# A change to a kernel

A Trainium2 kernel in raw Bass. Each change is traced through the code before it is run; then its result is given, and at the end why.

## The inputs

From the reference program:

~~~python
kernel_name = 'mk_gnn_ffn_d1_gnn_r8_a1a64c'
~~~

The reference program's inputs, by name, type and shape:

~~~text
x: float32 [12500, 256]
src: int32 [212500]
dst: int32 [212500]
edge_attr_32: float32 [212500, 32]
L0_gnn_W_down: float32 [64, 256]
L0_gnn_b_down: float32 [64]
L0_gnn_W_time: float32 [64, 32]
L0_gnn_b_time: float32 [64]
L0_gnn_W_fusion: float32 [64, 128]
L0_gnn_b_fusion: float32 [64]
L0_gnn_W_up: float32 [256, 64]
L0_gnn_b_up: float32 [256]
L0_ffn_sW1: float32 [256, 256]
L0_ffn_sb1: float32 [256]
L0_ffn_sW2: float32 [256, 128]
L0_ffn_sb2: float32 [128]
L0_ffn_sW3: float32 [128, 256]
L0_ffn_sb3: float32 [256]
L0_ffn_eW1: float32 [4, 256, 128]
L0_ffn_eb1: float32 [4, 128]
L0_ffn_eW2: float32 [4, 128, 64]
L0_ffn_eb2: float32 [4, 64]
L0_ffn_eW3: float32 [4, 64, 256]
L0_ffn_eb3: float32 [4, 256]
L0_ffn_gW: float32 [256, 4]
L0_ffn_gb: float32 [4]
~~~

## The kernel

This version passes the check below. Parts that the changes do not touch are left out, as marked.

~~~python
from contextlib import ExitStack
import concourse.bass as bass
import numpy as np
from concourse import mybir
P = 128
class Steps:
    def __init__(self):
        self.value_of = {}
        self.counts = {}
        self.queues = {}
    def engine(self, name, own_sem):
        queue = []
        self.queues[name] = queue
        def do(emit, needs=(), mark=None, sem=None):
            at = own_sem if sem is None else sem
            by = 1 if sem is None else 16
            signalled = mark is not None
            if signalled:
                self.counts[at] = self.counts.get(at, 0) + by
                assert mark not in self.value_of, mark
                self.value_of[mark] = (at, self.counts[at])
            queue.append((needs, emit, at if signalled else None, by))
        return do
    def emit(self, name, engine):
        seen = {}
        for needs, emit, sem, by in self.queues[name]:
            for need in needs:
                at, value = self.value_of[need]
                if seen.get(at, 0) < value:
                    engine.wait_ge(at, value)
                    seen[at] = value
            ins = emit(engine)
            if sem is not None:
                ins.then_inc(sem, by)
def weight_columns(d, a, ed, sh1, sh2, e, h1, h2, out):
    k = d // P
    return {
        "wd": (P, (k, a)), "wt": (ed + 1, (a,)), "wf_node": (a, (a,)), "wf_time": (a, (a,)), "wu": (a + 1, (d,)),
        "w1": (P, (k, sh1)), "w2": (P, (k, sh2)), "w3": (P, (out,)), "we1": (P, (e, k, h1)), "we2": (P, (e, h2)),
        "we3": (P, (e // 2, out)), "b3": (9 * (e + 1), (out,)), "b3_part": (9 * (e + 1), (3,)), "spread": (9 * (e + 1), (e // 2, P)), "wg": (P, (k, e)), "bg": (P, (e,)),
        "b_d": (a, (1,)), "b_f": (a, (1,)), "b_1": (P, (k,)), "b_2": (P, (1,)), "b_e1": (P, (e,)), "b_e2": (P, (e // 2,)),
    }
def gnn_ffn(nc, x, src_t, attr_t, weights, dims, out):
    f32, bf16, i32 = mybir.dt.float32, mybir.dt.bfloat16, mybir.dt.int32
    ALU, ACT, AX = mybir.AluOpType, mybir.ActivationFunctionType, mybir.AxisListType
    N, D = x.shape
    ET = src_t.shape[1]
    D, A, ED, SH1, SH2, E_, H1, H2, OUT = dims
    NT = -(-N // P)
    TG = 5
    EG = ET // TG
    assert TG * NT <= 512 and ET % TG == 0
    LG = 3
    NL = -(-EG // LG)
    R = 2
    CH = R * P
    SH = CH.bit_length() - 1
    CL = 8
    SHARES = (45, 35, 20)
    cuts = [0]
    for share in SHARES[:-1]:
        cuts.append(cuts[-1] + max(LG, EG * share // 100 // LG * LG))
    cuts.append(EG)
    parts = [(cuts[k], cuts[k + 1]) for k in range(len(SHARES))]
    part_of = [k for k, (g0, g1) in enumerate(parts) for _ in range(g0, g1)]
    loads = [-(-((g1 - g0) * TG * P // CH + NT) // CL) for g0, g1 in parts]
    n_ch = [n * CL for n in loads]
    offs_at = [sum(n_ch[:k]) for k in range(len(parts))]
    PT = max(g1 - g0 for g0, g1 in parts) * TG
    ONE, MID, LOW, LO, ROW = A, A + 1, 2 * A + 1, 3 * A + 1, 3 * A + 2
    SW = A + 1
    Z = 64
    TN = 4
    NG = -(-NT // TN)
    K = D // P
    assert (A, D, H1, H2, E_, SH1, SH2, OUT) == (64, 256, 128, 64, 4, 256, 128, 256)
    EPS = 1e-5
    nt = [min(TN, NT - TN * g) for g in range(NG)]
    rows = [[min(P, N - (TN * g + t) * P) for t in range(nt[g])] for g in range(NG)]
    tables = [nc.dram_tensor(f"table{k}", (n * CH, ROW), bf16, kind="Internal").ap() for k, n in enumerate(n_ch)]
    fused_dram = nc.dram_tensor("fused_node", (NG * A, TN * P), f32, kind="Internal").ap()
    x_ln = nc.dram_tensor("x_ln", (NG * P, TN * D), f32, kind="Internal").ap()
    with ExitStack() as ctx:
        def sb(name, shape, dt):
            return ctx.enter_context(nc.sbuf_tensor(name, shape, dt))
        def sem(name):
            return ctx.enter_context(nc.semaphore(name))
        s_pe, s_dve, s_act, s_pool = sem("s_pe"), sem("s_dve"), sem("s_act"), sem("s_pool")
        s_w, s_src, s_zero_tail, s_zero_ends = sem("s_w"), sem("s_src"), sem("s_zero_tail"), sem("s_zero_ends")
        NA, NP, NTB = 3, 6, 3
        s_attr = [sem(f"s_attr{i}") for i in range(NA)]
        s_scatter = [sem(f"s_scatter{i}") for i in range(NP)]
        s_fused = [sem(f"s_fused{i}") for i in range(2)]
        s_fused_in = [sem(f"s_fused_in{i}") for i in range(2)]
        s_table = [sem(f"s_table{i}") for i in range(NTB)]
        s_x = [sem(f"s_x{i}") for i in range(2)]
        s_xln = [sem(f"s_xln{i}") for i in range(2)]
        s_xln_in = [sem(f"s_xln_in{i}") for i in range(2)]
        s_out = [sem(f"s_out{i}") for i in range(2)]
        w_all = sb("w_all", list(weights.shape), f32)
        views, at = {}, 0
        for name, (used, shape) in weight_columns(*dims).items():
            free = int(np.prod(shape))
            v = w_all[0:used, at:at + free]
            at += free
            if len(shape) > 1:
                names = "abc"[:len(shape)]
                v = v.rearrange(f"p ({' '.join(names)}) -> p {' '.join(names)}", **dict(zip(names[1:], shape[1:])))
            views[name] = v
# ... lines 110 to 116 left out
        S = 9 * (E_ + 1)
# ... lines 118 to 126 left out
        before = sb("before", [P, P], bf16)
        notbefore = sb("notbefore", [P, P], bf16)
        ones_bf = sb("ones_bf", [P, P], bf16)
        ones = sb("ones", [P, P], f32)
        eps_col = sb("eps_col", [P, 1], f32)
        first_rank = sb("first_rank", [P, E_], f32)
        sums_all = sb("sums", [P, max(NT * SW, Z * ROW // 2)], f32)
        sums = sums_all[:, 0:NT * SW]
        offs = sb("offs", [1, sum(n_ch)], i32)
        ARENA = 39000
        arena = sb("arena", [P, ARENA], f32)
        top = [0]
        def carve(shape, dt, partitions=P):
# ... lines 140 to 144 left out
            if dt != f32:
                a = a.bitcast(dt)[:, 0:free]
            if len(shape) == 1:
                return a
            names = "abcd"[:len(shape)]
            return a.rearrange(f"p ({' '.join(names)}) -> p {' '.join(names)}",
                               **dict(zip(names[1:], shape[1:])))
# ... lines 152 to 155 left out
        b3_sum = carve([OUT], f32, S)
        src_i = carve([ET], i32)
        hi = carve([ET], bf16)
        lo = carve([ET], bf16)
        thr = carve([NT], f32)
        ge_count = carve([NT + 1], f32)
        tot = carve([NT + 1], f32)
        n_i = carve([NT], i32)
# ... lines 164 to 167 left out
        last_chunk = carve([NT], f32)
        zeros_row = carve([NT], f32)
        base = [carve([NT], f32) for _ in parts]
        chunk_col = carve([2], f32)
        zero_idx = carve([CH // Z], i32)
        iota_chunk = carve([max(n_ch)], f32)
        started = carve([max(n_ch)], bf16)
        attr = [carve([LG * TG * P], f32, ED + 1) for _ in range(NA)]
        pay = [carve([TG, ROW], bf16) for _ in range(NP)]
        pos = [carve([TG], i32) for _ in range(NP)]
        onehot = [carve([TG, NT], bf16) for _ in range(2)]
        picked = carve([TG, NT], f32)
# ... lines 180 to 182 left out
        tab_lo = [carve([CL, R], bf16) for _ in range(2)]
        sums_odd = carve([NT * SW], f32)
        junk_v = [carve([PT], bf16) for _ in range(3)]
        junk_a = [carve([PT], bf16) for _ in range(3)]
        shared_from = top[0]
        hi_i = carve([ET], i32)
        lo_i = carve([ET], i32)
        used_0 = top[0]
        top[0] = shared_from
# ... lines 192 to 240 left out
        w5_t = carve([TN * P], bf16, S)
        o = [carve([TN, D], f32) for _ in range(2)]
        assert max(used_1, top[0]) <= ARENA, (used_1, top[0])
        bank = [ctx.enter_context(nc.psum_tensor(f"bank{i}", [P, 512], f32)) for i in range(8)]
        steps = Steps()
        sp = steps.engine("sp", None)
        pe = steps.engine("pe", s_pe)
        dve = steps.engine("dve", s_dve)
        act = steps.engine("act", s_act)
        pool = steps.engine("pool", s_pool)
        def b3d(a, n, m):
            return a.unsqueeze(2).to_broadcast([a.shape[0], n, m])
        def b3r(a, n, m):
            return a.unsqueeze(1).to_broadcast([a.shape[0], n, m])
        sp(lambda e: e.dma_start(src_i, src_t), mark="src", sem=s_src)
        sp(lambda e: e.dma_start(w_all[:], weights), mark="weights", sem=s_w)
        def load_attr(n):
            first, m = n * LG, min(LG, EG - n * LG)
            needs = [("feat", (n - NA) * LG + LG - 1)] if n >= NA else ["attr_ones"]
            sp(lambda e: e.dma_start(attr[n % NA][0:ED, 0:m * TG * P],
                                     attr_t[:, first * TG * P:(first + m) * TG * P]),
               needs, ("attr", n), s_attr[n % NA])
        dve(lambda e: e.memset(sums_all[:], 0.0), mark="zeros")
        for a in attr:
            dve(lambda e, a=a: e.memset(a[ED:ED + 1, :], 1.0), mark=("attr_ones_", id(a)))
        dve(lambda e: e.memset(ones_bf[:], 1.0), mark="attr_ones")
        dve(lambda e: e.memset(ones[:], 1.0))
        dve(lambda e: e.memset(eps_col[:], EPS))
        dve(lambda e: e.memset(zeros_row, 0.0))
        dve(lambda e: e.memset(ge_count[:, NT:NT + 1], 0.0))
        dve(lambda e: e.memset(sums_odd, 0.0))
        for q in pay:
            dve(lambda e, q=q: e.memset(q[:, :, ONE:ONE + 1], 1.0))
        pool(lambda e: e.iota(iota_row[:], pattern=[[1, P]], base=0, channel_multiplier=0,
                              allow_small_or_imprecise_dtypes=True))
        pool(lambda e: e.iota(iota_bf[:], pattern=[[1, P]], base=0, channel_multiplier=0,
                              allow_small_or_imprecise_dtypes=True))
        pool(lambda e: e.iota(iota_col[:], pattern=[[0, 1]], base=0, channel_multiplier=1,
                              allow_small_or_imprecise_dtypes=True))
        pool(lambda e: e.iota(first_rank[:], pattern=[[-1, E_]], base=E_, channel_multiplier=0,
                              allow_small_or_imprecise_dtypes=True))
        pool(lambda e: e.iota(iota_chunk, pattern=[[1, max(n_ch)]], base=0, channel_multiplier=0,
                              allow_small_or_imprecise_dtypes=True), mark="iota")
        dve(lambda e: e.tensor_scalar(thr, iota_row[:, 0:NT], -1.0, 0.5, ALU.mult, ALU.add), ["iota"], "thr")
        dve(lambda e: e.tensor_copy(iota_wide[:], b3d(iota_bf[:], P, CL * R)))
        dve(lambda e: e.tensor_scalar(before[:], iota_row[:], iota_col[:, 0:1], None, ALU.is_gt))
        dve(lambda e: e.tensor_scalar(notbefore[:], iota_row[:], iota_col[:, 0:1], None, ALU.is_le))
        dve(lambda e: e.tensor_scalar(ident[:], iota_row[:], iota_col[:, 0:1], None, ALU.is_equal), mark="const")
        zsrc = sums_all[:].bitcast(bf16)
        for k, (g0, g1) in enumerate(parts):
            for r0 in range((g1 - g0) * TG * P, n_ch[k] * CH, P * Z):
                m = min(P * Z, n_ch[k] * CH - r0)
                q, left = m // Z, m % Z
                for c0, cn, w in ((r0, q, Z), (r0 + q * Z, 1, left)):
                    if cn and w:
                        sp(lambda e, k=k, c0=c0, cn=cn, w=w: e.dma_start(
                            tables[k][c0:c0 + cn * w, :].rearrange("(p r) c -> p (r c)", r=w), zsrc[0:cn, 0:w * ROW]),
                           ["zeros"], ("tail", k, c0), s_zero_tail)
                        steps.value_of["tail"] = steps.value_of[("tail", k, c0)]
        for n in range(min(NA, NL)):
            load_attr(n)
        dve(lambda e: e.tensor_scalar(hi_i, src_i, 7, None, ALU.arith_shift_right), ["src"], "hi_i")
        dve(lambda e: e.tensor_copy(hi, hi_i), ["hi_i"], "hi")
        dve(lambda e: e.tensor_scalar(lo_i, src_i, 127, None, ALU.bitwise_and), (), "lo_i")
        dve(lambda e: e.tensor_copy(lo, lo_i), ["lo_i"], "lo")
        def tiles_of(k):
            return hi[:, parts[k][0] * TG:parts[k][1] * TG], (parts[k][1] - parts[k][0]) * TG
        def sign_count(k, c):
            h, n = tiles_of(k)
            act(lambda e: e.activation(junk_a[c % 3][:, 0:n], h, ACT.Sign, bias=thr[:, c:c + 1], accum_out=ge_count[:, c:c + 1]),
                ["hi", "thr"] + ([("sign", k, c - 3)] if c > 3 else []) + ([("tot_ps", k - 1)] if k else []), ("sign", k, c))
        def compare_count(k, c, first):
            h, n = tiles_of(k)
            dve(lambda e: e.tensor_scalar(junk_v[c % 3][:, 0:n], h, float(c), None, ALU.is_ge, ALU.add, accum_out=ge_count[:, c:c + 1]),
                ["hi"] + ([("ge", k, c - 3)] if c >= first + 3 else []), ("ge", k, c))
        def sizes(k, split):
            n = tiles_of(k)[1]
            ps = bank[6]
            dve(lambda e: e.memset(ge_count[:, 0:1], float(n)), [("tot_ps", k - 1)] if k else [], ("ge_all", k))
            dve(lambda e: e.tensor_scalar(ge_count[:, 1:split], ge_count[:, 1:split], float(n), 0.5, ALU.add, ALU.mult),
                [("sign", k, split - 1)], ("ge_count", k))
            pe(lambda e: e.matmul(ps[:, 0:NT + 1], ones[:], ge_count, start=True, stop=True),
               [("ge_count", k), "const"] + last_read[6] + ([("ge", k, NT - 1)] if split < NT else []), ("tot_ps", k))
            dve(lambda e: e.tensor_copy(tot, ps[:, 0:NT + 1]), [("tot_ps", k)], ("tot", k))
            dve(lambda e: e.tensor_tensor(n_i, tot[:, 0:NT], tot[:, 1:NT + 1], ALU.subtract), [("tot", k)], ("n_i", k))
            dve(lambda e: e.tensor_scalar(c_i, n_i, SH, None, ALU.arith_shift_right), [("n_i", k)], ("c_i", k))
            dve(lambda e: e.tensor_scalar(n_chunks, c_i, 1.0, None, ALU.add), [("c_i", k)], ("n_chunks", k))
            dve(lambda e: e.tensor_tensor_scan(end_chunk, n_chunks, zeros_row, 0.0, ALU.add, ALU.add), [("n_chunks", k)], ("end_chunk", k))
            dve(lambda e: e.tensor_tensor(first_chunk, end_chunk, n_chunks, ALU.subtract), [("end_chunk", k)], ("first_chunk", k))
            dve(lambda e: e.tensor_scalar(last_chunk, end_chunk, -1.0, None, ALU.add), (), ("last_chunk", k))
            dve(lambda e: e.tensor_scalar(base[k], first_chunk, float(CH), None, ALU.mult), [("first_chunk", k)], ("base", k))
            pe(lambda e: e.matmul(ps[0:NT, 128:129], first_chunk[0:1, :], ones[0:1, 0:1], start=True, stop=True), [("first_chunk", k), ("tot", k)])
            pe(lambda e: e.matmul(ps[0:NT, 129:130], last_chunk[0:1, :], ones[0:1, 0:1], start=True, stop=True), [("last_chunk", k)], ("chunk_ps", k))
            dve(lambda e: e.tensor_copy(chunk_col[0:NT, :], ps[0:NT, 128:130]), [("chunk_ps", k)], ("chunk_col", k))
            last_read[6] = [("chunk_col", k)]
            for r in range(CH // Z):
                dve(lambda e, r=r: e.tensor_scalar(zero_idx[0:NT, r:r + 1], chunk_col[0:NT, 1:2], float(CH // Z), float(r), ALU.mult, ALU.add),
                    [("chunk_col", k)] + ([("ends", k - 1)] if k else []), ("zero_idx", k, r))
            zrows = tables[k].rearrange("(n r) c -> n (r c)", r=Z)
            for r in range(CH // Z):
                pool(lambda e, r=r: e.indirect_dma_start(
                    out=zrows, out_offset=bass.IndirectOffsetOnAxis(ap=zero_idx[0:NT, r:r + 1], axis=0),
                    in_=zsrc[0:NT, 0:Z * ROW], in_offset=None, bounds_check=n_ch[k] * CH // Z - 1, oob_is_err=False),
                     [("zero_idx", k, r), "tail"], ("ends", k) if r == CH // Z - 1 else ("end", k, r), s_zero_ends)
            dve(lambda e: e.tensor_scalar(started[0:NT, 0:n_ch[k]], iota_chunk[0:NT, 0:n_ch[k]], chunk_col[0:NT, 0:1], None, ALU.is_ge),
                [("chunk_col", k)], ("started", k))
            for i, c0 in enumerate(range(0, n_ch[k], 512)):
                w = min(512, n_ch[k] - c0)
                b = bank[7 - i % 2][0:1, 0:w]
                pe(lambda e, c0=c0, w=w, b=b: e.matmul(b, ones_bf[0:NT, 0:1], started[0:NT, c0:c0 + w], start=True, stop=True),
                   [("started", k)] + last_read[7 - i % 2], ("offs_ps", k, i))
                dve(lambda e, k=k, c0=c0, w=w, b=b: e.tensor_scalar(offs[0:1, offs_at[k] + c0:offs_at[k] + c0 + w], b, -1.0, float(SW), ALU.add, ALU.mult),
                    [("offs_ps", k, i)], ("offs", k, i))
                last_read[7 - i % 2] = [("offs", k, i)]
            steps.value_of[("sized", k)] = steps.value_of[("offs", k, (n_ch[k] - 1) // 512)]
        last_read = {6: [], 7: []}
        split = 1 + (NT - 1) * 50 // 100
        for c in range(1, split):
            sign_count(0, c)
        for c in range(split, NT):
            compare_count(0, c, split)
        sizes(0, split)
        places = bank[0][:, 0:TG * NT]
        places3 = places.rearrange("p (j b) -> p j b", j=TG)
        def feat_ps(g):
            return bank[1 + g % 2][:, 0:TG * A].rearrange("p (j a) -> p j a", j=TG)
        def free(g):
            return [("scattered", g - NP)] if g >= NP else []
        def bucket_onehot(g):
            dve(lambda e: e.tensor_tensor(onehot[g % 2], b3r(iota_bf[:, 0:NT], TG, NT), b3d(hi[:, g * TG:(g + 1) * TG], TG, NT), ALU.is_equal),
                [("counted", g - 2)] if g >= 2 else ["hi"], ("onehot", g))
        def features(g):
            for j in range(TG):
                t = (g % LG) * TG + j
                pe(lambda e, j=j, t=t: e.matmul(feat_ps(g)[:, j, :], attr[g // LG % NA][:, t * P:(t + 1) * P], wt, start=True, stop=True),
                   [("attr", g // LG), "weights", ("sized", 0)] + ([("rest", g - 2)] if g >= 2 else []), ("feat", g) if j == TG - 1 else None)
        def find_places(g):
            hot_g = onehot[g % 2]
            k = part_of[g]
            if g == parts[k][0]:
                pe(lambda e: e.matmul(places, ones[0:1, :], b3r(base[k][0:1, :], TG, NT), start=True, stop=True, skip_group_check=True),
                   [("base", k)] + ([("picked", g - 1)] if g else []), ("placed", k))
            pe(lambda e: e.matmul(places, before[:], hot_g.rearrange("p j b -> p (j b)"), start=False, stop=True, skip_group_check=True), [("onehot", g), "const"])
            for i in range(TG - 1):
                pe(lambda e, i=i: e.matmul(places3[:, i + 1:TG, :], ones_bf[:], b3r(hot_g[:, i, :], TG - 1 - i, NT), start=False, stop=True, skip_group_check=True),
                   (), ("places", g) if i == TG - 2 else None)
            dve(lambda e: e.tensor_tensor(picked, places3, hot_g, ALU.mult), [("places", g)] + ([("pos", g - 1)] if g else []), ("picked", g))
            def reduce_places(e):
                with nc.allow_low_precision(reason="one whole number below 2^24 and zeros: exact"):
                    return e.tensor_reduce(pos[g % NP], picked, AX.X, ALU.add)
            dve(reduce_places, [("picked", g)] + free(g), ("pos", g))
        def count_group(g):
            hot_g = onehot[g % 2]
            pe(lambda e: e.matmul(places, notbefore[:], hot_g.rearrange("p j b -> p (j b)"), start=False, stop=True, skip_group_check=True), [("picked", g)])
            for i in range(1, TG):
                pe(lambda e, i=i: e.matmul(places3[:, 0:i, :], ones_bf[:], b3r(hot_g[:, i, :], i, NT), start=False, stop=True, skip_group_check=True),
                   (), ("counted", g) if i == TG - 1 else None)
        def part_high(g):
            q = pay[g % NP]
            act(lambda e: e.activation(q[:, :, 0:A], feat_ps(g), ACT.Relu), [("feat", g)] + free(g), ("high", g))
            act(lambda e: e.activation(q[:, :, LO], lo[:, g * TG:(g + 1) * TG], ACT.Copy), ["lo"], ("lo", g))
            dve(lambda e: e.scalar_tensor_tensor(rest[g % 2], feat_ps(g), 0.0, q[:, :, 0:A], ALU.max, ALU.subtract),
                [("high", g)] + ([("low", g - 2)] if g >= 2 else []), ("rest", g))
        def part_mid(g):
            act(lambda e: e.activation(pay[g % NP][:, :, MID:MID + A], rest[g % 2], ACT.Copy), [("rest", g)], ("mid", g))
        def part_low(g):
            q = pay[g % NP]
            dve(lambda e: e.tensor_tensor(q[:, :, LOW:LOW + A], rest[g % 2], q[:, :, MID:MID + A], ALU.subtract),
                [("mid", g)], ("low", g))
        def scatter(g):
            q = g % NP
            k = part_of[g]
            for j in range(TG):
                pool(lambda e, j=j: e.indirect_dma_start(
                    out=tables[k], out_offset=bass.IndirectOffsetOnAxis(ap=pos[q][:, j:j + 1], axis=0),
                    in_=pay[q][:, j, :], in_offset=None, bounds_check=n_ch[k] * CH - 1, oob_is_err=False),
                     [("low", g), ("pos", g), ("lo", g), ("ends", k)],
                     ("scattered", g) if j == TG - 1 else ("scattering", g, j), s_scatter[q])
        edge_stages = [(2, count_group), (0, bucket_onehot), (1, find_places), (0, features), (3, part_low), (1, part_high),
                       (2, part_mid), (3, scatter)]
        BEHIND = max(lag for lag, _ in edge_stages)
        def node_first(a):
            n, w = nt[a], nt[a] * P
            xg, xb = xa[a % 2], x[a * TN * P:min((a + 1) * TN * P, N), :]
            def load():
                full = sum(r == P for r in rows[a])
                needs = [("xn_a", a - 2), ("xs_a", a - 2)] if a >= 2 else ["lo"]
                if full:
                    sp(lambda e: e.dma_start(xg[:, 0:full, :], xb[0:full * P, :].rearrange("(t p) d -> p t d", p=P)), needs, ("x_full", a), s_x[a % 2])
                if full < n:
                    sp(lambda e: e.dma_start(xg[0:rows[a][-1], full, :], xb[full * P:, :]), needs, ("x_part", a), s_x[a % 2])
                steps.value_of[("x", a)] = steps.value_of[("x_part" if full < n else "x_full", a)]
            def stats():
                for t in range(n):
                    dve(lambda e, t=t: e.bn_stats(stat_a[:, t, :], xg[:, t, :]), [("x", a)], ("stat_a", a, t))
                for t in range(n):
                    dve(lambda e, t=t: e.bn_aggr(mv_a[:, t, :], stat_a[:, t, :]), [("stat_a", a, t)] + ([("xn_a", a - 1)] if a else []), ("mv_a", a, t))
            def root():
                act(lambda e: e.activation(sd_a[:, 0:n], mv_a[:, 0:n, 1], ACT.Sqrt, bias=eps_col[:]), [("mv_a", a, n - 1)], ("sd_a", a))
            def normed():
                dve(lambda e: e.reciprocal(rs_a[:, 0:n], sd_a[:, 0:n]), [("sd_a", a)], ("rs_a", a))
                for t in range(n):
                    dve(lambda e, t=t: e.tensor_scalar(xn_a[:, t, :], xg[:, t, :], mv_a[:, t, 0:1], rs_a[:, t:t + 1], ALU.subtract, ALU.mult),
                        [("rs_a", a)] + ([("xt_ps", a - 1), ("xs_a", a - 1)] if a else []), ("xn_a", a) if t == n - 1 else None)
                dve(lambda e: e.tensor_tensor(xs_a[:, 0:n, :], xg[:, 0:n, :], xn_a[:, 0:n, :], ALU.add),
                    [("xn_a", a)] + ([("x_ln", a - 1)] if a else []), ("xs_a", a))
                sp(lambda e: e.dma_start(x_ln[a * P:(a + 1) * P, 0:n * D], xs_a[:, 0:n, :].rearrange("p t d -> p (t d)")),
                   [("xs_a", a)], ("x_ln", a), s_xln[a % 2])
            def transposes():
                for k in range(K):
                    for t in range(n):
                        pe(lambda e, k=k, t=t: e.transpose(bank[3 + k][:, t * P:(t + 1) * P], xn_a[:, t, k * P:(k + 1) * P], ident[:]),
                           [("xn_a", a)] + ([("xt_a", a - 1)] if a else []), ("xt_ps", a) if (k, t) == (K - 1, n - 1) else None)
            def evacuate():
                for k in range(K):
                    act(lambda e, k=k: e.activation(xt_a[:, k, 0:w], bank[3 + k][:, 0:w], ACT.Copy),
                        [("xt_ps", a)], ("xt_a", a) if k == K - 1 else None)
            def down():
                for k in range(K):
                    pe(lambda e, k=k: e.matmul(bank[5][0:A, 0:w], wd[:, k, :], xt_a[:, k, 0:w], start=k == 0, stop=k == K - 1),
                       [("xt_a", a)] + ([("fused_a", a - 1)] if a else []), ("down", a) if k == K - 1 else None)
            def down_relu():
                act(lambda e: e.activation(nf_a[:, 0:w], bank[5][0:A, 0:w], ACT.Relu, bias=b_d), [("down", a)], ("nf_a", a))
            def fuse():
                pe(lambda e: e.matmul(bank[5][0:A, 0:w], wf_node, nf_a[:, 0:w], start=True, stop=True), [("nf_a", a)], ("fuse", a))
            def keep():
                act(lambda e: e.activation(fused_a[a % 2][:, 0:w], bank[5][0:A, 0:w], ACT.Identity, bias=b_f),
                    [("fuse", a)] + ([("fused_kept", a - 2)] if a >= 2 else []), ("fused_a", a))
            def store():
                sp(lambda e: e.dma_start(fused_dram[a * A:(a + 1) * A, 0:w], fused_a[a % 2][:, 0:w]), [("fused_a", a)], ("fused_kept", a), s_fused[a % 2])
            return [load, lambda: None, stats, root, normed, transposes, evacuate, down, down_relu, fuse, keep, store]
        period = max(EG // (NG + 1), 1)
        at_group = {}
        for a in range(NG):
            for k, step in enumerate(node_first(a)):
                at_group.setdefault(a * max(period, 11) + k, []).append(step)
        room = max(1, parts[0][1] - 2 * NP - 4)
        per = -(-(NT - 1) * (len(parts) - 1) // room)
        at = NP
        for k in range(1, len(parts)):
            for c in range(1, NT, per):
                at_group.setdefault(at, []).append(lambda k=k, c=c: [sign_count(k, x_) for x_ in range(c, min(c + per, NT))])
                at += 1
            at_group.setdefault(at, []).append(lambda k=k: sizes(k, NT))
        all_zeroed = [("ends", len(parts) - 1)]
        def split_b3():
            dve(lambda e: e.tensor_copy(spread_bf[:], views["spread"]), ["weights"])
            dve(lambda e: e.tensor_copy(b3_high, b3), (), "b3_high")
            dve(lambda e: e.tensor_tensor(b3_rest, b3, b3_high, ALU.subtract), ["b3_high"], "b3_rest")
            dve(lambda e: e.tensor_copy(b3_mid, b3_rest), ["b3_rest"], "b3_mid")
            dve(lambda e: e.tensor_tensor(b3_low, b3_rest, b3_mid, ALU.subtract), ["b3_mid"], "b3_low")
            dve(lambda e: e.tensor_scalar(b3_sum, b3_high, b3_part[:, 0:1], None, ALU.mult), ["b3_high"], "b3_sum1")
            dve(lambda e: e.scalar_tensor_tensor(b3_sum, b3_mid, b3_part[:, 1:2], b3_sum, ALU.mult, ALU.add), ["b3_sum1", "b3_mid"], "b3_sum2")
            dve(lambda e: e.scalar_tensor_tensor(b3_bf[:], b3_low, b3_part[:, 2:3], b3_sum, ALU.mult, ALU.add), ["b3_sum2", "b3_low"], "b3_bf")
        at_group.setdefault(NP, []).append(split_b3)
        regs = []
        hots = [0]
        def sum_steps(k):
            t0 = sum(loads[:k])
            banks = [6, 7] if k < len(parts) - 1 else [3, 4, 5, 6, 7]
            done = [("scattered", g) for g in range(max(0, parts[k][1] - NP), parts[k][1])]
            def load(n):
                t = t0 + n
                sp(lambda e: e.dma_start(tab[t % NTB], tables[k][n * CL * CH:(n + 1) * CL * CH, :].rearrange("(c p r) w -> p c r w", p=P, r=R)),
                   ([("sum_ps", t - NTB)] if t >= NTB else []) + (done if n == 0 else []), ("tab", t), s_table[t % NTB])
            def make_hot(n):
                t = t0 + n
                two = t % 2
                dve(lambda e: e.tensor_copy(tab_lo[two], tab[t % NTB][:, :, :, LO]), [("tab", t)] + ([("hot", t - 2)] if t >= 2 else []), ("tab_lo", t))
                dve(lambda e: e.tensor_tensor(hot[two], iota_wide[:], b3r(tab_lo[two].rearrange("p c r -> p (c r)"), P, CL * R), ALU.is_equal),
                    [("tab_lo", t)] + ([("sum_ps", t - 2)] if t >= 2 else []), ("hot", t))
            def ps_of(n, c):
                h = 2 * n + c // 4
                return bank[banks[h % len(banks)]][:, (c % 4) * SW:(c % 4 + 1) * SW], banks[h % len(banks)]
            def add_up(n):
                t = t0 + n
                for c in range(CL):
                    ps, b = ps_of(n, c)
                    needs = [("hot", t)] + (last_read[b] if c % 4 == 0 else [])
                    for i, (r, c0, w) in enumerate([(r, c0, w) for r in range(R) for c0, w in ((0, SW), (MID, A), (LOW, A))]):
                        pe(lambda e, c=c, ps=ps, i=i, r=r, c0=c0, w=w: e.matmul(ps[:, 0:w], hot[t % 2][:, :, c * R + r], tab[t % NTB][:, c, r, c0:c0 + w],
                                                                                start=i == 0, stop=i == 3 * R - 1),
                           needs, (("sum_ps", t) if c == CL - 1 else ("sum_ps4", t)) if (c % 4, i) == (3, 3 * R - 1) else None)
                    if c % 4 == 3:
                        last_read[b] = [("added", t, c)]
            def add_in(n):
                t = t0 + n
                at_of = [None] * CL
                for c in range(CL):
                    def emit(e, c=c):
                        if not regs:
                            regs.extend(e.alloc_register(f"column{i}") for i in range(CL))
                        if c == 0:
                            e.reg_load(regs, offs[0:1, t * CL:(t + 1) * CL])
                            at_of[:] = [e.snap(r, min_val=0, max_val=(NT - 1) * SW) for r in regs]
                        d = (sums, sums_odd)[c % 2][:, bass.ds(at_of[c], SW)]
                        return e.tensor_tensor(d, d, ps_of(n, c)[0], ALU.add)
                    before_it = [("added", t, c - 2)] if c >= 2 else ([("added", t - 1, CL - 2 + c)] if t else [])
                    dve(emit, [("sum_ps4", t) if c < 4 else ("sum_ps", t), ("sized", k)] + all_zeroed + before_it, ("added", t, c))
            return load, make_hot, add_up, add_in
        def sum_turns(k):
            load, make_hot, add_up, add_in = sum_steps(k)
            n_loads = loads[k]
            def before_products(n):
                if n == -1:
                    for m in range(min(NTB - 1, n_loads)):
                        load(m)
                if 0 <= n and n + NTB - 1 < n_loads:
                    load(n + NTB - 1)
                if n >= 1:
                    add_in(n - 1)
                if n + 1 < n_loads:
                    make_hot(n + 1)
            def products(n):
                if 0 <= n < n_loads:
                    add_up(n)
            return [(lambda n=n: before_products(n), lambda n=n: products(n)) for n in range(-1, n_loads + 1)]
        first_in_group, last_in_group = {}, {}
        for k in range(len(parts) - 1):
            g0, g1 = parts[k + 1]
            start = g0 + BEHIND + NP + 2
            turns = sum_turns(k)
            stop = g1 + BEHIND
            for i, (dve_half, pe_half) in enumerate(turns):
                g = start + i * (stop - start) // len(turns)
                first_in_group.setdefault(g, []).append(dve_half)
                last_in_group.setdefault(g, []).append(pe_half)
        for g in range(max(EG + BEHIND, max(at_group) + 1)):
            for step in first_in_group.get(g, []):
                step()
            for lag, stage in edge_stages:
                if 0 <= g - lag < EG:
                    stage(g - lag)
            if g % LG == 0 and g and g // LG + NA - 1 < NL:
                load_attr(g // LG + NA - 1)
            for step in at_group.get(g, []) + last_in_group.get(g, []):
                step()
        for b in (3, 4, 5):
            last_read[b] = [("fused_a", NG - 1), ("xt_a", NG - 1)]
        for dve_half, pe_half in sum_turns(len(parts) - 1):
            dve_half()
            pe_half()
        last = sum(loads) - 1
        dve(lambda e: e.tensor_tensor(sums, sums, sums_odd, ALU.add), [("added", last, CL - 1), ("added", last, CL - 2)], "summed")
        summed = "summed"
        first_half_done = [(name, a) for a in range(max(0, NG - 2), NG) for name in ("x_ln", "fused_kept")]
        BX, BO, BH, BS, BG = (0, 1), (2, 3), (4, 5), 6, 7
        dve(lambda e: e.memset(minus_half, -0.5), [summed], "minus_half")
        dve(lambda e: e.memset(w5, 0.0), mark="w5_zero")
        dve(lambda e: e.memset(w5[:, :, 0, :, E_:E_ + 1], 1.0), ["w5_zero"], "w5_one")
        dve(lambda e: e.memset(fused[A:A + 1, :], 1.0), mark="fused_one")
        def half(i, t):
            return bank[i[t // 2]][:, (t % 2) * D:(t % 2 + 1) * D]
        def prev(name, g, back=1):
            return [(name, g - back)] if g >= back else []
        def load_xs(g):
            sp(lambda e: e.dma_start(xs[g % 2][:, 0:nt[g], :].rearrange("p t d -> p (t d)"), x_ln[g * P:(g + 1) * P, 0:nt[g] * D]),
               [summed] + first_half_done + prev("x1", g, 2), ("xs", g), s_xln_in[g % 2])
            sp(lambda e: e.dma_start(fused_in[g % 2][:, 0:nt[g] * P], fused_dram[g * A:(g + 1) * A, 0:nt[g] * P]),
               prev("pre", g, 2), ("fused_in", g), s_fused_in[g % 2])
        def light_mean(g):
            n = nt[g]
            s3 = sums[:, g * TN * SW:(g * TN + n) * SW].rearrange("p (t c) -> p t c", c=SW)
            dve(lambda e: e.tensor_scalar(cnt[:, 0:n], s3[:, :, A], 1.0, None, ALU.max), [summed], ("cnt", g))
            dve(lambda e: e.reciprocal(rcnt[:, 0:n], cnt[:, 0:n]), [("cnt", g)], ("rcnt", g))
            dve(lambda e: e.tensor_tensor(ntf[:, 0:n, :], s3[:, :, 0:A], b3d(rcnt[:, 0:n], n, A), ALU.mult),
                [("rcnt", g)] + prev("ntf_ps", g), ("ntf", g))
        def light_mean_t(g):
            n = nt[g]
            for t in range(n):
                pe(lambda e, t=t: e.transpose(bank[BS][0:A, t * P:(t + 1) * P], ntf[:, t, :], ident[:]),
                   [("ntf", g)] + prev("logits", g), ("ntf_ps", g) if t == n - 1 else None)
            act(lambda e: e.activation(ntf_t[:, 0:n * P], bank[BS][0:A, 0:n * P], ACT.Copy), [("ntf_ps", g)], ("ntf_t", g))
        def light_fuse(g):
            w = nt[g] * P
            pe(lambda e: e.matmul(bank[BS][0:A, 0:w], wf_time, ntf_t[:, 0:w], start=True, stop=True), [("ntf_t", g)], ("fuse_ps", g))
            dve(lambda e: e.tensor_tensor(pre[:, 0:w], bank[BS][0:A, 0:w], fused_in[g % 2][:, 0:w], ALU.add),
                [("fuse_ps", g), ("fused_in", g)] + prev("fused", g), ("pre", g))
            act(lambda e: e.activation(fused[0:A, 0:w], pre[:, 0:w], ACT.Relu), [("pre", g)], ("fused", g))
        def light_up(g):
# ... lines 621 to 632 left out
            for t in range(n):
                dve(lambda e, t=t: e.bn_aggr(mv[:, t, :], stat[:, t, :]), [("stat", g, t)] + prev("xn", g), ("mv", g, t))
            dve(lambda e: e.tensor_scalar(var_eps[:, 0:n], mv[:, 0:n, 1], EPS, None, ALU.add), [("mv", g, n - 1)], ("var_eps", g))
            pool(lambda e: e.tensor_tensor(rs[:, 0:n], var_eps[:, 0:n], minus_half[:, 0:n], ALU.pow), [("var_eps", g), "minus_half"] + prev("xn", g), ("rs", g))
            for t in range(n):
                dve(lambda e, t=t: e.tensor_scalar(xn[:, t, :], xq[:, t, :], mv[:, t, 0:1], rs[:, t:t + 1], ALU.subtract, ALU.mult),
                    [("rs", g)] + prev("y_ps", g), ("xn", g) if t == n - 1 else None)
        def light_y_t(g):
            n = nt[g]
            for k in range(K):
                for t in range(n):
                    pe(lambda e, k=k, t=t: e.transpose(bank[BX[k]][:, t * P:(t + 1) * P], xn[:, t, k * P:(k + 1) * P], ident[:]),
                       [("xn", g)], ("y_ps", g) if (k, t) == (K - 1, n - 1) else None)
            for k in range(K):
                act(lambda e, k=k: e.activation(yt[:, k, 0:n * P], bank[BX[k]][:, 0:n * P], ACT.Copy), [("y_ps", g)], ("yt", g) if k == K - 1 else None)
        def light_gate(g):
            n = nt[g]
            gp = bank[BS][:, 0:n * E_]
            for t in range(n):
                at = gp[:, t * E_:(t + 1) * E_]
                for k in range(K):
                    pe(lambda e, k=k, t=t, at=at: e.matmul(at, yt[:, k, t * P:(t + 1) * P], wg[:, k, :], start=k == 0, stop=k == K - 1),
                       [("yt", g), ("pre", g)], ("gate_ps", g) if (t, k) == (n - 1, K - 1) else None)
            g3 = gp.rearrange("p (t c) -> p t c", c=E_)
# ... lines 657 to 660 left out
        def light_top2(g):
            n = nt[g]
            last = [("ge", g)]
            at = [0]
            def link(emit):
                at[0] += 1
                dve(emit, [last[0]], ("top", g, at[0]))
                last[0] = ("top", g, at[0])
            v = lambda a: a[:, 0:n, :]
            c = lambda a: b3d(a[:, 0:n], n, E_)
# ... lines 671 to 673 left out
            def pick(m, sel):
                link(lambda e: e.tensor_reduce(m[:, 0:n], v(ge), AX.X, ALU.max))
                link(lambda e: e.tensor_tensor(v(sc), v(ge), c(m), ALU.is_equal))
                link(lambda e: e.tensor_tensor(v(sc), v(sc), b3r(first_rank[:], n, E_), ALU.mult))
                link(lambda e: e.tensor_reduce(mt[:, 0:n], v(sc), AX.X, ALU.max))
                link(lambda e: e.tensor_tensor(v(sel), v(sc), c(mt), ALU.is_equal))
# ... lines 680 to 700 left out
        uses = [0]
        def hidden(g, name, out_sb, parts, bias, needs):
            w = nt[g] * P
            u = uses[0]
            uses[0] += 1
            b = bank[BH[u % 2]]
            for i, (po, pn, lhs, rhs, first, final) in enumerate(parts):
                pe(lambda e, po=po, pn=pn, lhs=lhs, rhs=rhs, first=first, final=final: e.matmul(b[po:po + pn, 0:w], lhs, rhs, start=first, stop=final),
                   needs + ([("hid", u - 2)] if u >= 2 else []), ("hid_ps", u) if i == len(parts) - 1 else None)
            act(lambda e: e.activation(out_sb, b[:, 0:w], ACT.Relu, bias=bias), [("hid_ps", u)], ("hid", u))
            steps.value_of[(name, g)] = steps.value_of[("hid", u)]
        def shared1(g, m):
            w = nt[g] * P
            hidden(g, f"h1_{m}", h1[:, m, 0:w], [(0, P, w1[:, k, m * P:(m + 1) * P], yt[:, k, 0:w], k == 0, k == K - 1) for k in range(K)],
                   b_1[:, m:m + 1], [("yt", g)])
        def shared2(g):
            w = nt[g] * P
            hidden(g, "h2", h2[:, 0:w], [(0, P, w2[:, k, :], h1[:, k, 0:w], k == 0, k == K - 1) for k in range(K)], b_2, [("h1_0", g), ("h1_1", g)])
        def expert1(g, x_):
            w = nt[g] * P
            hidden(g, f"e1_{x_}", e1[:, x_, 0:w], [(0, P, we1[:, x_, k, :], yt[:, k, 0:w], k == 0, k == K - 1) for k in range(K)],
                   b_e1[:, x_:x_ + 1], [("yt", g)])
        def expert2(g, q):
            w = nt[g] * P
            hidden(g, f"e2_{q}", e2r[:, q, 0:w], [(i * H2, H2, we2[:, 2 * q + i, :], e1[:, 2 * q + i, 0:w], True, True) for i in range(2)],
                   b_e2[:, q:q + 1], [(f"e1_{2 * q}", g), (f"e1_{2 * q + 1}", g)])
        def weights_t(g):
            n = nt[g]
            for t in range(n):
                pe(lambda e, t=t: e.transpose(bank[BG][0:S, t * P:(t + 1) * P], w5[:, t, :, :, :].rearrange("p i j e -> p (i j e)"), ident[:]),
                   [("w5", g)], ("w5_ps", g) if t == n - 1 else None)
            act(lambda e: e.activation(w5_t[:, 0:n * P], bank[BG][0:S, 0:n * P], ACT.Copy), [("w5_ps", g)], ("w5_t", g))
        def spread(g, q):
            n = nt[g]
            pe(lambda e: e.matmul(bank[BG][:, 0:n * P], spread_bf[:, q, :], w5_t[:, 0:n * P], start=True, stop=True),
               [("w5_t", g) if q == 0 else ("mul0", g)], (f"spread{q}", g))
            dve(lambda e: e.tensor_tensor(e2[:, q, 0:n * P], e2r[:, q, 0:n * P], bank[BG][:, 0:n * P], ALU.mult),
                [(f"spread{q}", g), (f"e2_{q}", g)] + prev("out_ps", g), (f"mul{q}", g))
        def final(g, part):
            n = nt[g]
            if part == 0:
                terms = [(h2, w3, ("h2", g)), (w5_t, b3_bf[:], ("w5_t", g)), (e2[:, 0, :], we3[:, 0, :], ("mul0", g))]
            else:
                terms = [(e2[:, 1, :], we3[:, 1, :], ("mul1", g))]
            for i, (lhs, rhs, need) in enumerate(terms):
                for t in range(n):
                    pe(lambda e, t=t, i=i, lhs=lhs, rhs=rhs: e.matmul(half(BO, t), lhs[:, t * P:(t + 1) * P], rhs, start=part == 0 and i == 0 and t % 2 == 0,
                                                                      stop=part == 1, skip_group_check=True),
                       [need] + (prev("o", g) if part == 0 else []), ("out_ps", g) if (part, t) == (1, n - 1) else None)
        def finish(g):
# ... lines 751 to 758 left out
            if full:
                sp(lambda e: e.dma_start(out[r0:r0 + full * P, :].rearrange("(t p) d -> p t d", p=P), o[g % 2][:, 0:full, :]),
                   [("o", g)], ("stored_full", g), s_out[g % 2])
            if full < n:
                sp(lambda e: e.dma_start(out[r0 + full * P:N, :], o[g % 2][0:rows[g][-1], full, :]), [("o", g)], ("stored_part", g), s_out[g % 2])
            steps.value_of[("stored", g)] = steps.value_of[("stored_part" if full < n else "stored_full", g)]
        load_xs(0)
# ... lines 766 to 783 left out
        def wait_outputs(e):
            for g in range(max(0, NG - 2), NG):
                at, value = steps.value_of[("stored", g)]
                e.wait_ge(at, value)
        with nc.Block() as block:
            @block.sync
            def _(e):
                steps.emit("sp", e)
                wait_outputs(e)
            @block.tensor
            def _(e):
                steps.emit("pe", e)
            @block.vector
            def _(e):
                steps.emit("dve", e)
            @block.scalar
            def _(e):
                steps.emit("act", e)
            @block.gpsimd
            def _(e):
                steps.emit("pool", e)
def kernel(**inputs):
# ... lines 806 to 814 left out
    src = np.full((tiles * P,), node_tiles * P - 1, np.int32)
    src[:edges] = a["src"]
    attr = np.zeros((ed, tiles * P), np.float32)
    attr[:, :edges] = a["edge_attr_32"].T
    g, f = "L0_gnn_", "L0_ffn_"
    def by_partition(w):
        return w.reshape(-1, P, w.shape[-1]).transpose(1, 0, 2)
# ... lines 822 to 828 left out
    parts = {
# ... lines 830 to 834 left out
        "we3": ew3.reshape(e // 2, 2 * h2, -1).transpose(1, 0, 2), "b3": np.tile(np.vstack([a[f + "eb3"], a[f + "sb3"][None]]), (9, 1)), "b3_part": b3_part, "spread": spread,
# ... lines 836 to 843 left out
    at = 0
# ... lines 845 to 851 left out
    for name, v in given:
        v = np.ascontiguousarray(v)
        arrays[f"in_{name}"] = v
        args.append(nc.dram_tensor(f"in_{name}", v.shape, mybir.dt.from_np(v.dtype), kind="ExternalInput").ap())
    args.append(nc.dram_tensor("out_rows", (n, d), mybir.dt.float32, kind="ExternalOutput").ap())
# ... lines 857 to 859 left out
~~~

## The check

Each version is built for the chip and then run in the instruction-level simulator with its race detector on. The run must end, and the outputs must be finite and agree with the reference within bounds. A version can fail by a data race, a semaphore race, a deadlock, NaN or inf, wrong values, a read of memory that it has not written, or a refusal by the build. The simulator fills memory that was never written with NaN and refuses most reads of bytes that still belong to an earlier tile.

## Change 1, to the kernel above

~~~diff
--- before.py
+++ after.py
@@ -256,21 +256,10 @@
         sp(lambda e: e.dma_start(w_all[:], weights), mark="weights", sem=s_w)
         def load_attr(n):
             first, m = n * LG, min(LG, EG - n * LG)
-            needs = [("feat", (n - NA) * LG + LG - 1)] if n >= NA else ["attr_ones"]
+            needs = [("feat", (n - NA) * LG + LG - 1)] if n >= NA else [("attr_ones", NA - 1)]
             sp(lambda e: e.dma_start(attr[n % NA][0:ED, 0:m * TG * P],
                                      attr_t[:, first * TG * P:(first + m) * TG * P]),
                needs, ("attr", n), s_attr[n % NA])
-        dve(lambda e: e.memset(sums_all[:], 0.0), mark="zeros")
-        for a in attr:
-            dve(lambda e, a=a: e.memset(a[ED:ED + 1, :], 1.0), mark=("attr_ones_", id(a)))
-        dve(lambda e: e.memset(ones_bf[:], 1.0), mark="attr_ones")
-        dve(lambda e: e.memset(ones[:], 1.0))
-        dve(lambda e: e.memset(eps_col[:], EPS))
-        dve(lambda e: e.memset(zeros_row, 0.0))
-        dve(lambda e: e.memset(ge_count[:, NT:NT + 1], 0.0))
-        dve(lambda e: e.memset(sums_odd, 0.0))
-        for q in pay:
-            dve(lambda e, q=q: e.memset(q[:, :, ONE:ONE + 1], 1.0))
         pool(lambda e: e.iota(iota_row[:], pattern=[[1, P]], base=0, channel_multiplier=0,
                               allow_small_or_imprecise_dtypes=True))
         pool(lambda e: e.iota(iota_bf[:], pattern=[[1, P]], base=0, channel_multiplier=0,
@@ -282,27 +271,42 @@
         pool(lambda e: e.iota(iota_chunk, pattern=[[1, max(n_ch)]], base=0, channel_multiplier=0,
                               allow_small_or_imprecise_dtypes=True), mark="iota")
         dve(lambda e: e.tensor_scalar(thr, iota_row[:, 0:NT], -1.0, 0.5, ALU.mult, ALU.add), ["iota"], "thr")
+        dve(lambda e: e.tensor_scalar(hi_i, src_i, 7, None, ALU.arith_shift_right), ["src"], "hi_i")
+        dve(lambda e: e.tensor_copy(hi, hi_i), ["hi_i"], "hi")
+        pool(lambda e: e.memset(sums_all[:], 0.0), ["iota"], "zeros")
+        before_it = "zeros"
+        for i, a in enumerate(attr):
+            pool(lambda e, a=a: e.memset(a[ED:ED + 1, :], 1.0), [before_it], ("attr_ones", i))
+            before_it = ("attr_ones", i)
+        pool(lambda e: e.memset(sums_odd, 0.0), [before_it], "sums_odd")
+        before_it = "sums_odd"
+        dve(lambda e: e.memset(ones_bf[:], 1.0))
+        dve(lambda e: e.memset(ones[:], 1.0))
+        dve(lambda e: e.memset(eps_col[:], EPS))
+        dve(lambda e: e.memset(zeros_row, 0.0))
+        dve(lambda e: e.memset(ge_count[:, NT:NT + 1], 0.0))
+        for i, q in enumerate(pay):
+            pool(lambda e, q=q: e.memset(q[:, :, ONE:ONE + 1], 1.0), [before_it], ("pay_one", i))
+            before_it = ("pay_one", i)
         dve(lambda e: e.tensor_copy(iota_wide[:], b3d(iota_bf[:], P, CL * R)))
         dve(lambda e: e.tensor_scalar(before[:], iota_row[:], iota_col[:, 0:1], None, ALU.is_gt))
         dve(lambda e: e.tensor_scalar(notbefore[:], iota_row[:], iota_col[:, 0:1], None, ALU.is_le))
         dve(lambda e: e.tensor_scalar(ident[:], iota_row[:], iota_col[:, 0:1], None, ALU.is_equal), mark="const")
         zsrc = sums_all[:].bitcast(bf16)
-        for k, (g0, g1) in enumerate(parts):
+        def zero_tail(k):
+            g0, g1 = parts[k]
             for r0 in range((g1 - g0) * TG * P, n_ch[k] * CH, P * Z):
                 m = min(P * Z, n_ch[k] * CH - r0)
                 q, left = m // Z, m % Z
                 for c0, cn, w in ((r0, q, Z), (r0 + q * Z, 1, left)):
                     if cn and w:
-                        sp(lambda e, k=k, c0=c0, cn=cn, w=w: e.dma_start(
+                        sp(lambda e, c0=c0, cn=cn, w=w: e.dma_start(
                             tables[k][c0:c0 + cn * w, :].rearrange("(p r) c -> p (r c)", r=w), zsrc[0:cn, 0:w * ROW]),
                            ["zeros"], ("tail", k, c0), s_zero_tail)
-                        steps.value_of["tail"] = steps.value_of[("tail", k, c0)]
+                        steps.value_of[("tail", k)] = steps.value_of[("tail", k, c0)]
+        zero_tail(0)
         for n in range(min(NA, NL)):
             load_attr(n)
-        dve(lambda e: e.tensor_scalar(hi_i, src_i, 7, None, ALU.arith_shift_right), ["src"], "hi_i")
-        dve(lambda e: e.tensor_copy(hi, hi_i), ["hi_i"], "hi")
-        dve(lambda e: e.tensor_scalar(lo_i, src_i, 127, None, ALU.bitwise_and), (), "lo_i")
-        dve(lambda e: e.tensor_copy(lo, lo_i), ["lo_i"], "lo")
         def tiles_of(k):
             return hi[:, parts[k][0] * TG:parts[k][1] * TG], (parts[k][1] - parts[k][0]) * TG
         def sign_count(k, c):
@@ -341,7 +345,7 @@
                 pool(lambda e, r=r: e.indirect_dma_start(
                     out=zrows, out_offset=bass.IndirectOffsetOnAxis(ap=zero_idx[0:NT, r:r + 1], axis=0),
                     in_=zsrc[0:NT, 0:Z * ROW], in_offset=None, bounds_check=n_ch[k] * CH // Z - 1, oob_is_err=False),
-                     [("zero_idx", k, r), "tail"], ("ends", k) if r == CH // Z - 1 else ("end", k, r), s_zero_ends)
+                     [("zero_idx", k, r), ("tail", k)], ("ends", k) if r == CH // Z - 1 else ("end", k, r), s_zero_ends)
             dve(lambda e: e.tensor_scalar(started[0:NT, 0:n_ch[k]], iota_chunk[0:NT, 0:n_ch[k]], chunk_col[0:NT, 0:1], None, ALU.is_ge),
                 [("chunk_col", k)], ("started", k))
             for i, c0 in enumerate(range(0, n_ch[k], 512)):
@@ -354,7 +358,9 @@
                 last_read[7 - i % 2] = [("offs", k, i)]
             steps.value_of[("sized", k)] = steps.value_of[("offs", k, (n_ch[k] - 1) // 512)]
         last_read = {6: [], 7: []}
-        split = 1 + (NT - 1) * 50 // 100
+        split = 1 + (NT - 1) * 42 // 100
+        dve(lambda e: e.tensor_scalar(lo_i, src_i, 127, None, ALU.bitwise_and), (), "lo_i")
+        dve(lambda e: e.tensor_copy(lo, lo_i), ["lo_i"], "lo")
         for c in range(1, split):
             sign_count(0, c)
         for c in range(split, NT):
@@ -478,6 +484,7 @@
         per = -(-(NT - 1) * (len(parts) - 1) // room)
         at = NP
         for k in range(1, len(parts)):
+            at_group.setdefault(at, []).append(lambda k=k: zero_tail(k))
             for c in range(1, NT, per):
                 at_group.setdefault(at, []).append(lambda k=k, c=c: [sign_count(k, x_) for x_ in range(c, min(c + per, NT))])
                 at += 1
~~~

### Trace

1. The hunks, in order.
- `load_attr` waits on `("attr_ones", NA - 1)`. The DVE memset block is removed.
- `hi_i` and `hi` move up. `sums_all`, three attr rows, `sums_odd` and six `pay` ONE columns are cleared or set on Pool in a chain on `s_pool`. `ones_bf`, `ones`, `eps_col`, `zeros_row` and the `ge_count` end column stay on DVE.
- The tail zeroing becomes `zero_tail(k)` on SP and `s_zero_tail`. Only `zero_tail(0)` is placed early, and the mark becomes `("tail", k)`.
- The end-zeroing Pool DMAs wait on `("tail", k)`.
- `split` uses 42 percent, and `lo_i`/`lo` move after it.
- `zero_tail(k)` for k = 1, 2 goes into `at_group`.

2. Attr rows. The Pool values are iota = 1, zeros = 2, `attr_ones` 0 to 2 = 3 to 5, `sums_odd` = 6, `pay_one` 0 to 5 = 7 to 12. SP waits for 5 before `load_attr(0)`, and PE waits `("attr", 0)` from that DMA. The row of ones is therefore ordered before `features`.

3. Constants on DVE. `ones_bf`, `ones` and `eps_col` carry no mark, but later DVE marks follow them. DVE is strict FIFO, and PE waits on "const". The `ge_count` end column is set before `ge_all` and `("ge_count", 0)`, which the sizing matmul waits for. `iota_wide` reads `iota_bf` after the `thr` instruction waited on "iota". These close.

4. Moved reads. `hi_i` waits on "src" and `hi` waits on `hi_i`. `lo_i` reads the same `src_i` on the same engine after that wait, and `lo` waits on `lo_i`. `node_first` waits on "lo" before loading over the shared arena, and "lo" still follows "hi" on DVE. The overlay is protected as before, so far as printed. `carve` is left out.

5. `split`. ACT counts c = 1 to split-1 and DVE counts split to NT-1. `compare_count(0, c, split)` starts its junk reuse wait at split+3. The scaling covers `1:split` after `("sign", 0, split - 1)`, and the matmul also waits `("ge", 0, NT - 1)`. Every column is written once for either ratio.

6. `sums` and `sums_odd`. `add_in` on DVE reads both. It waits `all_zeroed = [("ends", 2)]`. The ends DMAs are issued by Pool after its chained memsets, and `pay_one` 0 waited for `s_pool` at 6. Both memsets are thus complete before those DMAs are issued, which closes the DVE read.

The late tails also read `sums_all` as `zsrc`. Pool waits `("tail", 2)`, the total over all tails, before ends(2), so the first `add_in` write follows every tail read.

7. `pay_one` 5. Does anything wait for `s_pool` at 12? `pay_one` 1 to 5 wait for 7 to 11. `scatter(5)` waits low, pos, lo and ends, none of which comes from `s_pool`. It reads `pay[5][:, j, :]`, the ONE column included. The Trainium skill's GPSIMD Engine Reference says that consecutive Pool instructions are not a barrier between the Q7 cores, and that completion gates only what waits on the semaphore. The memset of `pay[5]` and the DMA reading it therefore have issue order on Pool and no wait. This stays open as a possible data race. It is met at `scatter(5)`, in loop trip 8.

8. `s_zero_tail`, values. Let part 0 have m0 tail DMAs and part 1 have m1. Each adds 16. `("tail", 0)` is (s_zero_tail, 16·m0), `("tail", 1)` is 16·(m0+m1), and `("tail", 2)` is the total. m0 and m1 are at least 1, since `n_ch[k] * CH` exceeds the edge rows by at least NT chunks.

Before the change the single "tail" was the total, so only all the increments together could meet the wait. Now Pool waits for a partial total. Can an increment from `zero_tail(1)` arrive while that wait, or the part 0 DMAs, are outstanding?

9. What holds SP back. `zero_tail(1)` sits in `at_group[NP]`, trip 6, with need `["zeros"]`, already met. Earlier on SP, behind the `src` and weights loads, are these:
- the part 0 tails, none waited for on SP
- `load_attr(0..2)`
- the load of x(0), which needs "lo"
- `load_attr(3)`, which needs `("feat", 2)`
- the `x_ln` store, which needs `("xs_a", 0)`
- `load_attr(4)`, which needs `("feat", 5)`

`feat` 5 needs attr 1, `("sized", 0)` and `("rest", 3)`. `rest` 3 needs `high` 3 and `low` 1. `free(g)` is empty for g < 6, so no `scattered` mark enters. `sized` comes from PE and DVE only, and `zero_idx` for k = 0 waits for nothing from Pool.

No edge leads from Pool's `wait_ge(s_zero_tail, 16·m0)` to the issue of `zero_tail(1)`.

10. Does sharing one SP queue order the increments? The Trainium skill's DMA page says completion is not FIFO per issuing engine. It also warns that two DMAs in flight sharing one semaphore can fill each other's count. If a part 0 tail has landed 8 of its 16 and a part 1 tail adds 8, Pool passes at 16·m0. That is a wait that different increments can meet.

11. Middle and last trips. `zero_tail(2)` is appended at the same `at` as `sizes(1)`. Its SP issue has no dependency on Pool's wait for `("tail", 1)`, so the pattern repeats. For k = 2 the value is the total, which is sound. `s_zero_ends` differs. Pool itself waits `("ends", 0)` in `scatter(0)` before reaching the ends(1) DMAs, so those increments follow the wait.

12. Deadlock and build. `("tail", k)` is filled during tracing and read only in `steps.emit`, so no key is missing. SP's late tails wait only on `zeros`, so no cycle appears. The Pool memsets write SBUF only, never PSUM. `sum_turns` is printed, and it adds no wait on the tails.

13. Weighing. The partial count on `s_zero_tail` is unordered with `zero_tail(1)` by structure, on every schedule, and is met around trip 6. The unwaited `pay[5]` memset comes later, at trip 8, and depends on how Pool order is credited. The forecast is a semaphore race on `s_zero_tail`, with a data race on `pay[5]` as the second candidate.

Verdict before the run: it fails with a semaphore race (chance of passing: 8 in 100).

### Result

The version failed with a semaphore race.

~~~text
SemaphoreRace: SP (I-71) increments semaphore 106:s_zero_tail from 64 to 80 and is not ordered after Pool (I-37841)'s wait for it >= 64, which can be met by SP (I-58) (incremented it to 64) and also by this update: on hardware the wait may pass after either.
~~~

## Trying a fix

Steps 8 to 10 found it: Pool's wait for 64 is ("tail", 0), four part 0 tails ending with I-58, and I-71 is the first tail of zero_tail(1). Each part needs its own s_zero_tail. Step 7's unwaited ("pay_one", 5) is mended alongside.

~~~diff
--- before.py
+++ after.py
@@ -87,5 +87,6 @@
             return ctx.enter_context(nc.semaphore(name))
         s_pe, s_dve, s_act, s_pool = sem("s_pe"), sem("s_dve"), sem("s_act"), sem("s_pool")
-        s_w, s_src, s_zero_tail, s_zero_ends = sem("s_w"), sem("s_src"), sem("s_zero_tail"), sem("s_zero_ends")
+        s_w, s_src, s_zero_ends = sem("s_w"), sem("s_src"), sem("s_zero_ends")
+        s_zero_tail = [sem(f"s_zero_tail{k}") for k in range(len(parts))]
         NA, NP, NTB = 3, 6, 3
         s_attr = [sem(f"s_attr{i}") for i in range(NA)]
@@ -303,5 +304,5 @@
                         sp(lambda e, c0=c0, cn=cn, w=w: e.dma_start(
                             tables[k][c0:c0 + cn * w, :].rearrange("(p r) c -> p (r c)", r=w), zsrc[0:cn, 0:w * ROW]),
-                           ["zeros"], ("tail", k, c0), s_zero_tail)
+                           ["zeros"], ("tail", k, c0), s_zero_tail[k])
                         steps.value_of[("tail", k)] = steps.value_of[("tail", k, c0)]
         zero_tail(0)
@@ -421,5 +422,5 @@
                     out=tables[k], out_offset=bass.IndirectOffsetOnAxis(ap=pos[q][:, j:j + 1], axis=0),
                     in_=pay[q][:, j, :], in_offset=None, bounds_check=n_ch[k] * CH - 1, oob_is_err=False),
-                     [("low", g), ("pos", g), ("lo", g), ("ends", k)],
+                     [("low", g), ("pos", g), ("lo", g), ("ends", k), ("pay_one", q)],
                      ("scattered", g) if j == TG - 1 else ("scattering", g, j), s_scatter[q])
         edge_stages = [(2, count_group), (0, bucket_onehot), (1, find_places), (0, features), (3, part_low), (1, part_high),
~~~

Each ("tail", k) becomes the full total of its own semaphore, so no other part's increment can meet Pool's wait. Pool waits for all three before the last ends DMA, so the reads of sums_all still precede add_in. The scatter now waits for its ONE column, set earlier on Pool, so no cycle arises. Two more semaphores are used. A left-out use of s_zero_tail or an uncovered shared buffer is the remaining risk. Chance of passing: 86 in 100.

The patched version passed the check.

The pass confirms that separate semaphores end the race on `s_zero_tail`; the patched version was not run on a chip. This cures the fault, since each tail wait asks for all its semaphore receives. It costs two semaphores and keeps the change whole. The `("pay_one", q)` need adds a new wait only at `scatter(5)`. No run tested that hunk alone, so its necessity is unproven.

## Why change 1 failed

The rule comes from the message, and the Trainium skill's DMA page backs it: when two DMAs in flight share a semaphore, one can fill the other's count. Here the increment by I-71 is ordered neither after Pool's wait for 64 nor after all the increments which that wait counted; either order would have made it safe.

Trip 6 comes well after part 0's tails; a chip was not run.

The trace in hindsight. The outcome was reached by the right cause. Steps 8 to 10 decided it: partial totals as wait values, SP's needs walked back without meeting Pool's wait on the tails, and completion that is not FIFO per issuing engine.

Two statements in the trace are too strong, and neither changes the outcome. Step 8 says that the spare rows amount to at least NT chunks, but `loads` divides the edge rows by `CH` rounding down, so the code guarantees only more than NT - 1 chunks. Step 9 says that `sized` comes from PE and DVE only, but `("ge_count", 0)` also waits for ACT's `("sign", 0, split - 1)`, and "thr" and "const" rest on Pool's "iota". None of these adds a path through Pool's wait on the tails.

Step 11's repeat, `zero_tail(2)` against the wait for `("tail", 1)`, also holds in the code, though the message names one pair. The per-part semaphores mend both.

Step 7's second candidate, the last `pay_one` memset at `s_pool` 12, is not settled by the result. The patched version orders it with `("pay_one", q)` in `scatter`. Whether it alone would fail is not run. Step 4 rested in part on `carve`, which is left out.

To carry over. When DMAs that share one semaphore are moved from a single early batch to several later ones, and the wait drops from the total to a running partial, check for each wait that the next batch's issue depends on that wait or on the increments it counted, or that the batch has its own semaphore.
